# GraphSAGE mean layers and a GCN layer through a dense adjacency matrix

A Trainium2 kernel in raw Bass, and a series of changes to it. Each change is traced through the code, then its result is given.

The edges are scattered into dense adjacency tables in DRAM, and every neighbour sum is a matmul against panels of those tables. Operands are split into a high and a low float32r half: the scalar engine writes the high half, the vector engine the low half, and the tensor engine accumulates their products in the eight PSUM banks of `ps`. The first layer goes through `linear(N0, t)` and `self_turned`, the second multiplies half-size blocks as seven products for each of two weights, and the last adds a GCN step and a residual to the normalised rows. The sync engine issues most loads, and buffers such as `raw_slots`, `fetched`, `late` and the arena are reused between phases. Each engine runs its own fixed order, and counted semaphores such as `w_lo_done`, `h_sum`, `acc_free` and `block_in` order the engines and the reuse of slots and banks.

## The inputs

The reference program's inputs, by name, type and shape:

~~~text
x: float32 [1250, 1024]
src: int32 [20000]
dst: int32 [20000]
L0_gnn_W_self0: float32 [1024, 1024]
L0_gnn_W_neigh0: float32 [1024, 1024]
L0_gnn_b0: float32 [1024]
L0_gnn_W_self1: float32 [1024, 1024]
L0_gnn_W_neigh1: float32 [1024, 1024]
L0_gnn_b1: float32 [1024]
L1_gnn_W: float32 [1024, 1024]
L1_gnn_b: float32 [1024]
~~~

## The kernel

This version passes the check below. Parts that the changes do not touch are left out, as marked.

~~~python
from contextlib import ExitStack
import concourse.bass as bass
from concourse import mybir
P = 128
T = 128
EP = 125
BANK = 512
WINDOW = 48
NO_NODE = 4095
SKIP = 1 << 22
KEY_SHIFT = 2048
EPS = 1e-5
F32 = mybir.dt.float32
F32R = mybir.dt.float32r
I32 = mybir.dt.int32
ACT = mybir.ActivationFunctionType
ALU = mybir.AluOpType
AX_X = mybir.AxisListType.X
def build(nc, x, src, dst, w_self0, w_neigh0, b0, w_self1, w_neigh1, b1, w_gcn, b_gcn, out):
    N, D = x.shape
    E = src.shape[0]
    NT = -(-N // T)
    LAST = N - (NT - 1) * T
    KD = D // P
    EC = E // EP
    GROUPS = NT
    RUN = EC // GROUPS
    HALO = RUN + 2 * WINDOW
    PER = NT * T
    PW = 2 * T
    PANEL = PER * PW
    PSIZE = NT * PW
    CELLS = PER * PER
    PAD_E = E + 2 * WINDOW
    KEY_LOAD, PAIR_KEYS = 1000, 8
    WIDE = 4 * T
    assert D == KD * P and E == EC * EP and EC == GROUPS * RUN and PER * KD == NT * D
    assert N < KEY_SHIFT - 1 and SKIP > CELLS and WIDE == BANK and KD == 8 and NT == 10
    CHUNKS = ((0, 2), (2, 4), (6, 2), (8, 2))
    CHUNKS0 = ((0, 4), (4, 4), (8, 2))
    NEEDS = (3, 7, 9, GROUPS)
    LATE_K = (4, 5, 6, 7, 0, 1, 2, 3)
    BLOCK_ORDER = (6, 4, 5, 7, 0, 1, 2, 3)
    N0, S0, GCN = range(3)
    HALF = NT // 2
    KH = KD // 2
    HD = D // 2
    XOP = HALF * KH * 2 * T
    WOP = KH * 2 * HD
    OPS = NT * D
    PRODUCT_BANKS = ((0, 1, 2, 3, 4), (0, 1, 2, 3, 4), (5, 6, 7, 0, 1), (2, 3, 4, 5, 6), (7, 0, 1, 2, 3), (7, 0, 1, 2, 3), (4, 5, 6, 7, 0))
    assert NT == 2 * HALF and KD == 2 * KH and HALF == 5 and XOP + WOP <= OPS and HD == BANK
    with ExitStack() as ctx:
        def sb(name, shape, dt):
            return ctx.enter_context(nc.sbuf_tensor(name, shape, dt))
        def sem(name):
            return ctx.enter_context(nc.semaphore(name))
        def sems(name, n):
            return [sem(f"{name}{i}") for i in range(n)]
        def dram(name, shape, dt=F32):
            return nc.dram_tensor(name, shape, dt, kind="Internal").ap()
# ... lines 62 to 71 left out
        U_AT, WX_AT, R_AT, E_AT, END = (base + n for n in (0, 81920, 163840, 188416, 197120))
        sb("arena", [P, (END - base) // 4], F32)
        def at(name, shape, dt, offset):
            return nc.alloc_sbuf_tensor_at(name, shape, dt, offset=offset)
        u = at("u", [P, 2, NT, 2, HD], F32R, U_AT)
# ... lines 77 to 84 left out
        key = at("key", [P, GROUPS, HALO], F32, E_AT)
        same_eq = at("same_eq", [P, RUN, WINDOW], F32, E_AT + 4480)
        repeat = at("repeat", [P, 4, RUN], F32, E_AT + 7552)
        pairs = at("pairs", [P, EC], F32, E_AT + 7808)
        late = at("late", [P, 2, D], F32, E_AT)
        spare = [at(f"spare{i}", [P, D], F32, U_AT + (i + 1) * 4 * OPS - 4 * D) for i in range(2)]
        first_rows = at("first_rows", [P, 4, D], F32, U_AT + 8 * D)
        w = wx[:, 0:KD * 2 * D].rearrange("p (k h d) -> p k h d", k=KD, h=2)
        xs = wx[:, KD * 2 * D:2 * OPS].rearrange("p (s k j) -> p s k j", s=2, k=KD)
        ones_r = sb("ones_r", [P, P], F32R)
        bias = sb("bias", [P, D], F32)
        ident = sb("ident", [P, P], F32)
        b0r = sb("b0r", [KD, P], F32)
# ... lines 98 to 117 left out
        rstd = sb("rstd", [P, 2], F32)
        eps = sb("eps", [P, 1], F32)
        scrap_dve = sb("scrap_dve", [P, 1], F32)
        scrap_act = sb("scrap_act", [P, 1], F32)
        ps = ctx.enter_context(nc.psum_tensor("ps", [P, 8, BANK], F32))
        u_flat = u[:, :, :, :, :].rearrange("p a t h d -> p (a t h d)")
        raw_slots = [raw[:, 0, :], raw[:, 1, :], outb[:, 0, :], outb[:, 1, :], late[:, 0, :], late[:, 1, :],
                     *(first_rows[:, i, :] for i in range(4))]
        E_WORDS = GROUPS * HALO
        EDGES_AT, KEYS_AT = 6 * D, 7 * D + BANK
        e_dst = u_flat[:, EDGES_AT:EDGES_AT + E_WORDS].bitcast(I32).rearrange("p (g c) -> p g c", g=GROUPS)
        e_src = u_flat[:, KEYS_AT:KEYS_AT + E_WORDS].bitcast(I32).rearrange("p (g c) -> p g c", g=GROUPS)
        pad_ids = u_flat[0:1, EDGES_AT:EDGES_AT + 4 * WINDOW].bitcast(I32)
        ZERO_RUN = CELLS // P // 4
# ... lines 132 to 134 left out
        def panels_at(region, first, n):
            return region[:, first:first + n * PSIZE].rearrange("p (n k j) -> p k n j", n=n, k=NT)
        m1_panels = [panels_at(wx, OPS + PSIZE * i, n) for i, n in ((0, 1), (1, 2), (0, 1), (2, 1))]
        XT_AT = KD * 2 * D
# ... lines 139 to 150 left out
        def left_part(features, nodes):
            return ht[:, features * KH:(features + 1) * KH, nodes * HALF * T:(nodes + 1) * HALF * T]
        def by_pair(part):
            return part.rearrange("p k (q j) -> p q k j", j=T)
# ... lines 155 to 158 left out
        def product_bank(g, i, p):
            return (PRODUCT_BANKS[i][p] + g) % 8
        def copied(g, i, p):
            return (bank_copied, HALF * (2 * g + i) + p + 1)
        def summed(g, i, p):
            return (combined, HALF * (5 * g + i - 2) + p + 1)
        def yd_of(t):
            first = OPS + 2 * D * t if t < HALF else 2 * D * (t - HALF)
            return wx[:, first:first + 2 * D].rearrange("p (h d) -> p h d", h=2)
        def quarter(buf, j):
            return buf.rearrange("p a d -> p (a d)")[:, j * BANK:j * BANK + WIDE]
        staged = [quarter(outb[:, :, :], j) for j in range(4)]
        fetched = [quarter(xin[:, :, :], j) for j in range(4)]
        g_out = [buf.rearrange("p (n h j) -> p n h j", h=2, j=T)
                 for buf in (outb[:, 0, :], outb[:, 1, :], raw[:, 0, :], dinv_row[:, :, :].rearrange("p a j -> p (a j)"))]
        def by_tile(ap):
            return ap.rearrange("p (n j) -> p n j", j=T)
        def rows(t):
            return LAST if t == NT - 1 else T
        def pair_bank(i):
            return ps[:, 2 * i:2 * i + 2, :].rearrange("p a b -> p (a b)")
        def acc_pair(q, t):
            if q == N0:
                return t % 2
            if q == GCN:
                return (1, 3, 0)[t % 3]
            return (2 * NT + t) % 3
        def acc_index(q, t):
            return {N0: 0, "MEAN1": NT, GCN: 2 * NT}[q] + t
        edges_pad = sem("edges_pad")
        edges_copied = sem("edges_copied")
        edges_in = sem("edges_in")
        pads_set = sem("pads_set")
# ... lines 192 to 207 left out
        same = sem("same")
        batch_ready = sem("batch_ready")
        prescattered = sem("prescattered")
        scattered_in = sems("scattered_in", 4)
        scattered_out = sem("scattered_out")
        x_full = sems("x_full", 2)
        raw_full = sems("raw_full", 10)
        xt_stored = sems("xt_stored", 2)
        xk_full = sems("xk_full", 4)
        xt_full = sems("xt_full", 2)
        m1_full = sems("m1_full", 4)
        p1_full = sems("p1_full", 3)
        m2_full = sems("m2_full", 4)
        s0_stored = sems("s0_stored", 4)
        s0_in = sems("s0_in", 4)
        g_stored = sems("g_stored", 4)
        stored = sems("stored", 2)
        res_full = sems("res_full", 2)
        wt_in = sems("wt_in", 2)
        wt_stored = sems("wt_stored", 2)
        block_in = sems("block_in", 4)
# ... lines 229 to 289 left out
        g_free = sem("g_free")
        s_step = sem("s_step")
        scol_full = sem("scol_full")
        sfac_done = sem("sfac_done")
        r_done = sem("r_done")
        weights = [w_neigh0, w_self0, wt_scr]
        raw_slot, raw_count, loads = {}, {}, [0] * 10
        for l in (N0, S0, GCN):
            for k in range(KD):
                raw_slot[l, k] = 4 + k % 2 if l == GCN else 2 + k if l == N0 and k >= 4 else k % 4
                loads[raw_slot[l, k]] += 1
                raw_count[l, k] = loads[raw_slot[l, k]]
        S0_STEPS = [(c, k) for c in range(3) for k in (LATE_K if c == 2 else range(KD))]
        S0_BLOCKS = [(c, d) for c in range(3) for d in BLOCK_ORDER]
        H_BLOCKS = [(c, d) for c in range(4) for d in range(KD)]
        def s0_bank_free(bank):
            return 2 * KD + BLOCK_ORDER.index(bank) + 1
        def h_bank(m):
            return (4 + m) % 6
        def g_bank(m):
            return (0, 1, 2, 3, 6, 7)[m % 6]
        def node_cols(chunk):
            return min(chunk[1] * T, N - chunk[0] * T)
        def xk_count(i):
            return 16 * (i // 4 + 1 + max(0, i // 4 - 2 * KD // 4 + 1))
        def lines(chunk):
            t0, n = chunk
            return slice(t0 * T, (t0 + n) * T)
        def node_rows(t):
            return slice(t * T, min((t + 1) * T, N))
        def s0_used_by(i):
            return (s0_full, KD * (i // KD + 1)) if i % KD == KD - 1 else (s0_used, (KD - 1) * (i // KD) + i % KD + 1)
        def last_use(k):
            return s0_used_by(2 * KD + LATE_K.index(k))
        def w_row(l, k, h):
            return u_flat[:, (2 * k + h) * D:(2 * k + h + 1) * D] if l == GCN else w[:, k, h, :]
# ... lines 326 to 329 left out
        def _(sp):
            def load_x(t):
                if t >= 2:
                    sp.wait_ge(xt_turned, t - 1)
                sp.dma_start(xin[0:rows(t), t % 2, :], x[node_rows(t), :]).then_inc(x_full[t % 2], 16)
            def load_w(l, k):
                slot = raw_slot[l, k]
                sp.dma_start(raw_slots[slot], weights[l][k * P:(k + 1) * P, :]).then_inc(raw_full[slot], 16)
            def load_panels(table, c, where, full):
                t0, n = CHUNKS[c]
                for i in range(n // 2):
                    p = t0 // 2 + i
                    sp.dma_start(where[:, :, i, :].bitcast(F32), table[p * PANEL:(p + 1) * PANEL, :].rearrange(
                        "(k p j) o -> p k (j o)", p=P, j=PW)).then_inc(full[c], 16)
            def load_tile(t):
                sp.dma_start(g_tile[:, t % 2, :, :].bitcast(F32), xt_scr[t, :, :, :]).then_inc(xt_full[t % 2], 16)
            def load_block(g, r, c):
                i = {(0, 0): (0, 0), (1, 0): (1, 3), (0, 1): (2, 2), (1, 1): (3, 1)}[r, c][g]
                weight = (w_neigh1, w_self1)[g]
                sp.dma_start(blocks[i], weight[r * HD:(r + 1) * HD, c * HD:(c + 1) * HD].rearrange("(k p) j -> p k j", p=P)
                             ).then_inc(block_in[i], 16)
# ... lines 351 to 361 left out
            def load_chunk_1(c):
# ... lines 363 to 366 left out
                else:
                    sp.wait_ge(h_full, KD * (c - 1))
                    sp.wait_ge(dsum_done, sum(n for _, n in CHUNKS[:c - 1]) // 2)
                for b in range(c + 1):
                    sp.wait_ge(scattered_in[b], 16 * RUN * (NEEDS[b] - (NEEDS[b - 1] if b else 0)))
                load_panels(adj_in, c, m1_panels[c], m1_full)
            load_x(0)
            for k in range(5):
                load_w(N0, k)
            load_x(1)
            for k in range(5, KD):
                load_w(N0, k)
            sp.dma_start(b0r[:, :], b0.rearrange("(k p) -> k p", p=P)).then_inc(b0_full, 16)
            for t in range(2, NT):
                load_x(t)
            for k in range(4):
                sp.wait_ge(w_lo_done, KD * S0)
                load_w(S0, k)
            for i, (c, k) in enumerate(S0_STEPS):
                t0, n = CHUNKS0[c]
                if i == 2:
                    for row in range(4, KD):
                        sp.wait_ge(w_lo_done, KD * S0 + row - 3)
                        load_w(S0, row)
                if i == 0:
                    sp.wait_ge(acc_full, acc_index(N0, NT - 2) + 1)
                    sp.wait_ge(xt_stored[0], 16 * NT // 2)
                elif i == 2:
                    sp.wait_ge(acc_full, acc_index(N0, NT - 1) + 1)
                    sp.wait_ge(xt_stored[1], 16 * NT // 2)
                elif i >= 4:
# ... lines 398 to 412 left out
            load_chunk_1(1)
            sp.wait_ge(xt_turned, NT)
            for m, (c, d) in enumerate(H_BLOCKS):
                for i in [S0_BLOCKS.index((b, d)) for b in {0: (0,), 1: (0, 1), 2: (1,), 3: (2,)}[c]]:
                    sp.wait_ge(s0_stored[i % 4], 16 * (i // 4 + 1))
                if m >= 4:
                    sp.wait_ge(h_sum, m - 3)
                sp.dma_start(fetched[m % 4][:, 0:CHUNKS[c][1] * T], s0t_scr[d, :, lines(CHUNKS[c])]).then_inc(s0_in[m % 4], 16)
                if m in (15, 19):
                    load_chunk_1(2 + m // 17)
                if m == 0:
                    load_block(0, 0, 0)
                    sp.dma_start(bias[:, :], b1.rearrange("(a d) -> a d", a=1).broadcast_to([P, D])).then_inc(bias_full, 16)
                if m == 4:
                    sp.wait_ge(batch_ready, GROUPS)
                    load_block(0, 0, 1)
                if m == 24:
                    for j in range(4):
                        sp.wait_ge(s0_stored[j], 16 * 6)
                    load_block(0, 1, 0)
            sp.wait_ge(h_sum, KD * 4)
            load_block(0, 1, 1)
            for i in range(7):
                store_left(i)
                if i >= 3:
                    sp.wait_ge(right_lo, i + 1)
# ... lines 439 to 451 left out
            for t in range(NT):
                if t < 3:
                    sp.wait_ge(right_lo, 11 if t == 0 else 14)
                else:
                    sp.wait_ge(acc_full, acc_index("MEAN1", t - 3) + 1)
                table = adj_in[t // 2 * PANEL:(t // 2 + 1) * PANEL, :].rearrange("(k p j) o -> p k (j o)", p=P, j=PW)
                sp.dma_start(p1_tile[t].bitcast(F32), table[:, :, t % 2 * T:(t % 2 + 1) * T]).then_inc(p1_full[t % 3], 16)
                if t < KD:
                    if t < 2:
                        sp.wait_ge(right_lo, 12)
                    else:
                        sp.wait_ge(wt_stored[t % 2], 16 * (t // 2))
                    sp.dma_start(late[:, t % 2, :], w_gcn[t * P:(t + 1) * P, :]).then_inc(wt_in[t % 2], 16)
            sp.wait_ge(scattered_out, 16 * EC)
            sp.wait_ge(acc_full, acc_index("MEAN1", NT - 2) + 1)
            load_panels(adj_out, 0, m2_panels[0], m2_full)
            sp.wait_ge(stage_sum, NT)
            sp.dma_start(bias[:, :], b_gcn.rearrange("(a d) -> a d", a=1).broadcast_to([P, D])).then_inc(bias_full, 16)
            for s in range(2):
                sp.wait_ge(wt_stored[s], 16 * KD // 2)
            load_w(GCN, 0)
            load_w(GCN, 1)
            sp.wait_ge(acc_full, acc_index("MEAN1", NT - 1) + 1)
            for c in range(1, 4):
                if c == 3:
# ... lines 477 to 479 left out
                for k in {1: (2, 3), 2: (4, 5), 3: (6,)}[c]:
                    sp.wait_ge(w_lo_done, KD * GCN + k - 1)
                    load_w(GCN, k)
            for t in range(NT):
# ... lines 484 to 488 left out
                if t >= 2:
                    sp.wait_ge(acc_full, acc_index(GCN, t - 2) + 1)
                if t in [t0 for t0, n in CHUNKS[1:]]:
                    c = [t0 for t0, n in CHUNKS].index(t)
# ... lines 493 to 495 left out
                if t == 1:
                    sp.wait_ge(w_lo_done, KD * GCN + 6)
                    load_w(GCN, 7)
                    for j in range(4):
# ... lines 500 to 502 left out
                    for s in range(2):
                        sp.wait_ge(stored[s], 16 * NT // 2)
                        sp.dma_start(xin[:, s, :], y_scr[node_rows(s), :]).then_inc(res_full[s], 16)
                if t >= 2:
                    sp.wait_ge(acc_free, acc_index(GCN, t - 2) + 1)
                    sp.dma_start(xin[0:rows(t), t % 2, :], y_scr[node_rows(t), :]).then_inc(res_full[t % 2], 16)
            sp.wait_ge(stored[0], 16 * NT)
            sp.wait_ge(stored[1], 16 * (NT + 1))
# ... lines 511 to 568 left out
        def _(act):
# ... lines 570 to 613 left out
            def store_s0(i):
                c, d = S0_BLOCKS[i]
                act.wait_ge(s0_free, i + 1)
                act.dma_start(s0t_scr[d, :, lines(CHUNKS0[c])], staged[i % 4][:, 0:CHUNKS0[c][1] * T]).then_inc(s0_stored[i % 4], 16)
            act.wait_ge(b0c_ready, 1)
            for i, (c, d) in enumerate(S0_BLOCKS):
                act.wait_ge(s0_full, i + 1)
                if i == 0:
                    act.wait_ge(w_lo_done, KD * (S0 + 1))
                if i >= 4:
                    act.wait_ge(s0_stored[i % 4], 16 * (i // 4))
                width = CHUNKS0[c][1] * T
                nc.scalar.activation(staged[i % 4][:, 0:width], ps[:, d, 0:width], ACT.Identity, bias=b0c[:, d:d + 1]).then_inc(s0_free, 1)
                store_s0(i)
            def u1_high(half, t0):
                act.wait_ge(product, HALF * (13 + half))
                act.wait_ge(*summed(0, 6, HALF - 1))
                if t0 > 0:
                    act.wait_ge(self_added, NT - 1 + half)
                nc.scalar.activation(u[:, half, t0:t0 + HALF, 0, :], u1[:, t0:t0 + HALF, half * HD:(half + 1) * HD], ACT.Copy
                                     ).then_inc(u1_hi_done, 1)
            def left_high(i):
                if i < 2:
                    act.wait_ge(h_done, KD * 2)
                    act.wait_ge(h_full, KD * 3 + KH if i == 0 else KD * 4)
                else:
                    act.wait_ge(product, HALF * (i - 1))
                    act.wait_ge(left_stored[i % 2], 16 * (i // 2))
                if i in (2, 3, 4, 5):
                    act.wait_ge(left_sum, {2: 3, 3: 2, 4: 1, 5: 4}[i])
                elif i == 6:
                    act.wait_ge(h_done, KD * 4)
                    act.wait_ge(pad_zero, 1)
                nc.scalar.activation(left_op[i % 2][:, :, :, 0, :], lefts[i], ACT.Copy).then_inc(left_hi, 1)
            def right_high(n):
                g, i = n // 7, n % 7
                if n < 2:
                    act.wait_ge(h_full, KD * 3 + KH if n == 0 else KD * 4)
                else:
                    act.wait_ge(product, HALF * (n - 1))
                if i in (0, 1, 5):
                    slot = {0: (0, 0), 1: (1, 3), 5: (3, 1)}[i][g]
                    act.wait_ge(block_in[slot], 16 * (g + 1))
                else:
                    act.wait_ge(right_sum, 4 * g + {2: 2, 3: 3, 4: 1, 6: 4}[i])
                nc.scalar.activation(right_op[n % 2][:, :, 0, :], rights[g][i], ACT.Copy).then_inc(right_hi, 1)
            def keep_first(g, p):
# ... lines 661 to 663 left out
                else:
                    act.wait_ge(left_lo, 7)
                nc.scalar.activation(result[g][:, p, HD:D], ps[:, product_bank(g, 0, p), :], ACT.Copy).then_inc(bank_copied, 1)
            def evict_11(g, p):
                act.wait_ge(product, HALF * (7 * g + 1) + p + 1)
                nc.scalar.activation(result[g][:, p, 0:HD], ps[:, product_bank(g, 0, p), :], ACT.Copy).then_inc(bank_copied, 1)
            for m, (c, d) in enumerate(H_BLOCKS):
                act.wait_ge(h_sum, m + 1)
                t0 = CHUNKS[c][0]
                cell = ht[:, d, t0 * T:t0 * T + node_cols(CHUNKS[c])]
                nc.scalar.activation(cell, cell, ACT.Relu).then_inc(h_done, 1)
                if m == 27:
                    act.wait_ge(dscale_step, 1)
                    nc.scalar.activation(dsqrt[:, :], dsum[:, :], ACT.Sqrt).then_inc(dsqrt_done, 1)
                if m == 28:
                    left_high(0)
                if m == 29:
                    right_high(0)
            for n in range(14):
                g, i = n // 7, n % 7
                if n + 1 < 7:
                    left_high(n + 1)
                for p in range(HALF):
# ... lines 687 to 700 left out
            for t in range(NT):
                root(t, t)
                act.wait_ge(norm_done, t + 1)
                act.dma_start(y_scr[node_rows(t), :], outb[0:rows(t), t % 2, :]).then_inc(stored[t % 2], 16)
                if t == 0:
                    act.wait_ge(u1_lo_done, 4)
                nc.scalar.activation(yd_of(t)[:, 0, :], outb[:, t % 2, :], ACT.Copy, scale=dscale[:, t:t + 1]).then_inc(yd_hi_done, 1)
                if 1 <= t <= KD:
                    k = t - 1
                    act.wait_ge(wt_turned, k + 1)
                    nc.scalar.activation(late[:, k % 2, :], pair_bank(3), ACT.Copy).then_inc(wt_copied, 1)
                    act.wait_ge(wt_copied, k + 1)
                    act.dma_start(wt_scr.rearrange("(k p) o -> p k o", p=P)[:, :, k * P:(k + 1) * P],
                                  late[:, k % 2, :].rearrange("p (k o) -> p k o", k=KD)).then_inc(wt_stored[k % 2], 16)
            def store_g(m):
                c, d = H_BLOCKS[m]
# ... lines 717 to 721 left out
            for m, (c, d) in enumerate(H_BLOCKS):
                act.wait_ge(g_full, m + 1)
                if m == 0:
                    act.wait_ge(acc_free, acc_index("MEAN1", NT - 1) + 1)
                    for s in range(2):
                        act.wait_ge(stored[s], 16 * NT // 2)
# ... lines 728 to 739 left out
            for t in range(NT):
                root(t, NT + t)
                s = t % 2
                if t < NT - 1:
                    act.wait_ge(norm_done, NT + t + 1)
                    act.dma_start(out[node_rows(t), :], outb[0:rows(t), s, :]).then_inc(stored[s], 16)
                else:
                    for n in range(2):
                        cols = slice(n * BANK, (n + 1) * BANK)
                        act.wait_ge(norm_done, NT + t + 1 + n)
                        act.dma_start(out[node_rows(t), cols], outb[0:rows(t), s, cols]).then_inc(stored[s], 16)
        @block.vector
        def _(dve):
# ... lines 753 to 814 left out
            def repeats(g):
                STEPS = 9
# ... lines 817 to 904 left out
            def left_low(i):
                dve.wait_ge(left_hi, i + 1)
                nc.vector.tensor_tensor(left_op[i % 2][:, :, :, 1, :], lefts[i], left_op[i % 2][:, :, :, 0, :].bitcast(F32), ALU.subtract
                                        ).then_inc(left_lo, 1)
            def right_low(n):
                dve.wait_ge(right_hi, n + 1)
                nc.vector.tensor_tensor(right_op[n % 2][:, :, 1, :], rights[n // 7][n % 7], right_op[n % 2][:, :, 0, :].bitcast(F32),
                                        ALU.subtract).then_inc(right_lo, 1)
# ... lines 913 to 928 left out
            def right_sums(g, i):
                slots = ((0, 1, 2, 3), (0, 3, 2, 1))[g]
                if i == 0:
                    dve.wait_ge(block_in[slots[0]], 16 * (g + 1))
                    dve.wait_ge(block_in[slots[2]], 16 * (g + 1))
                    nc.vector.tensor_tensor(b12[g], b12[g], b11[g], ALU.subtract).then_inc(right_sum, 1)
                elif i == 1:
                    dve.wait_ge(block_in[slots[3]], 16 * (g + 1))
                    dve.wait_ge(right_sum, 4 * g + 1)
                    if g == 0:
                        dve.wait_ge(h_full, KD * 4)
                    else:
                        dve.wait_ge(left_lo, 7)
                    nc.vector.tensor_tensor(t2[g], b22[g], b12[g], ALU.subtract).then_inc(right_sum, 1)
                elif i == 2:
                    dve.wait_ge(right_sum, 4 * g + 2)
                    dve.wait_ge(right_lo, 7 * g + 1)
                    nc.vector.tensor_tensor(b11[g], t2[g], b11[g], ALU.subtract).then_inc(right_sum, 1)
                else:
                    dve.wait_ge(right_sum, 4 * g + 2)
                    dve.wait_ge(right_lo, 7 * g + 2)
                    nc.vector.tensor_tensor(b21[g], t2[g], b21[g], ALU.subtract).then_inc(right_sum, 1)
            def after_product(g, i, p):
                bank = ps[:, product_bank(g, i, p), :]
                c12, c21, c22 = result[g][:, p, HD:D], result[g][:, HALF + p, 0:HD], result[g][:, HALF + p, HD:D]
                dve.wait_ge(product, HALF * (7 * g + i) + p + 1)
                if i == 2:
                    dve.wait_ge(*copied(g, 0, p))
                    nc.vector.tensor_tensor(c12, bank, c12, ALU.add).then_inc(combined, 1)
                elif i == 3:
                    dve.wait_ge(*summed(g, 2, p))
                    dve.wait_ge(right_lo, 7 * g + 3)
                    dve.wait_ge(right_sum, 4 * g + 4)
                    nc.vector.tensor_tensor(c21, bank, c12, ALU.add).then_inc(combined, 1)
                elif i == 4:
                    dve.wait_ge(*summed(g, 3, p))
                    if g == 0:
                        dve.wait_ge(left_lo, 5)
                    nc.vector.tensor_tensor(c22, bank, c21, ALU.add).then_inc(combined, 1)
                elif i == 5:
                    if g == 1:
                        dve.wait_ge(self_added, p + 1)
                    nc.vector.tensor_tensor(c12, bank, c12, ALU.add).then_inc(combined, 1)
                elif i == 6:
                    if g == 1:
                        dve.wait_ge(self_added, HALF + p + 1)
                    nc.vector.tensor_tensor(c21, c21, bank, ALU.subtract).then_inc(combined, 1)
            def stage_bias(t):
                dve.wait_ge(stage_in[t % 3], 16 * (t // 3 + 1))
                if t == 0:
                    dve.wait_ge(bias_full, 16)
                nc.vector.tensor_tensor(stage[t % 3], stage[t % 3], bias[:, :], ALU.add).then_inc(stage_sum, 1)
            def add_self(t):
                dve.wait_ge(stage_sum, t + 1)
                if t < HALF:
                    dve.wait_ge(*summed(1, 3, t))
                    dve.wait_ge(*copied(1, 1, t))
                else:
                    dve.wait_ge(*summed(1, 4, t - HALF))
                nc.vector.tensor_tensor(s1[:, t, :], s1[:, t, :], stage[t % 3], ALU.add).then_inc(self_added, 1)
            def u1_low(half, t0):
                dve.wait_ge(u1_hi_done, 2 * half + t0 // HALF + 1)
                nc.vector.tensor_tensor(u[:, half, t0:t0 + HALF, 1, :], u1[:, t0:t0 + HALF, half * HD:(half + 1) * HD],
                                        u[:, half, t0:t0 + HALF, 0, :].bitcast(F32), ALU.subtract).then_inc(u1_lo_done, 1)
            for m, (c, d) in enumerate(H_BLOCKS):
# ... lines 994 to 996 left out
                if d == 0:
                    dve.wait_ge(deg_full, c + 1)
                    if c >= 2:
                        dve.wait_ge(dcol_full, c - 1)
                    nc.vector.tensor_scalar(row, ps[:, 6 + c % 2, 0:width], 1.0, None, ALU.max).then_inc(deg_read, 1)
                    dve.wait_ge(deg_read, c + 1)
                    nc.vector.reciprocal(row, row).then_inc(dinv_row_done, 1)
                    dve.wait_ge(dinv_row_done, c + 1)
                cell = ht[:, d, t0 * T:t0 * T + width]
                dve.wait_ge(h_full, m + 1)
                if m == 0:
                    nc.vector.memset(ht[:, :, N:PER], 0.0).then_inc(pad_zero, 1)
                nc.vector.tensor_tensor(cell, ps[:, h_bank(m), 0:width], row, ALU.mult).then_inc(h_free, 1)
                dve.wait_ge(h_free, m + 1)
                dve.wait_ge(s0_in[m % 4], 16 * (m // 4 + 1))
                nc.vector.tensor_tensor(cell, cell, fetched[m % 4][:, 0:width], ALU.add).then_inc(h_sum, 1)
                if 1 <= d <= n // 2:
                    done = t0 // 2 + d
                    nc.vector.tensor_reduce(dpart[:, :], m1_panels[c][:, :, d - 1, :].bitcast(F32), AX_X, ALU.add).then_inc(dsum_part, 1)
                    dve.wait_ge(dsum_part, done)
                    nc.vector.tensor_tensor(dsum[:, :], dsum[:, :], dpart[:, :], ALU.add).then_inc(dsum_done, 1)
                    dve.wait_ge(dsum_done, done)
                    if done == NT // 2:
                        nc.vector.tensor_scalar(dsum[:, :], dsum[:, :], 1.0, None, ALU.add).then_inc(dscale_step, 1)
                if d == 5:
                    dve.wait_ge(dcol_full, c + 1)
                    nc.vector.tensor_copy(dinv[:, t0:t0 + n], ps[:, 6 + c % 2, 0:n]).then_inc(dcol_read, 1)
                if m == 26:
                    right_sums(0, 0)
                elif m == 29:
                    left_low(0)
                elif m == 30:
                    right_low(0)
            dve.wait_ge(pad_zero, 1)
            for n in range(14):
                g, i = n // 7, n % 7
                if n < 6:
                    left_low(n + 1)
                for p in range(HALF):
                    if i >= 2:
                        after_product(g, i, p)
                    if p == 0 and n < 13:
                        right_low(n + 1)
                    if n == 0 and p == 1:
                        for j in range(3):
# ... lines 1042 to 1069 left out
                    elif n == 11 and p == 3:
                        stage_bias(5)
                    elif n == 12 and p in (1, 2, 3):
                        if p > 1:
                            stage_bias(p + 4)
                        add_self(p + 4)
                    elif n == 13 and p < 2:
                        stage_bias(p + 8)
                        add_self(p + 8)
                    elif n == 13 and p >= 3:
                        u1_low(0, (p - 3) * HALF)
            for t0 in (0, HALF):
                u1_low(1, t0)
            for t in range(NT):
                s = t % 2
                z = outb[:, s, :]
                dve.wait_ge(acc_full, acc_index("MEAN1", t) + 1)
                if t >= 2:
                    dve.wait_ge(stored[s], 16 * (t // 2))
                else:
                    dve.wait_ge(right_lo, 14)
                if t < HALF:
                    dve.wait_ge(*summed(1, 5, t))
                else:
                    dve.wait_ge(*summed(1, 6, t - HALF))
                nc.vector.scalar_tensor_tensor(z, pair_bank(acc_pair("MEAN1", t))[:, :], dinv[:, t:t + 1], s1[:, t, :],
                                               ALU.mult, ALU.add).then_inc(acc_free, 1)
                dve.wait_ge(acc_free, acc_index("MEAN1", t) + 1)
                for n in range(2):
                    half_stats(s, n)
# ... lines 1100 to 1139 left out
            for t in range(NT):
# ... lines 1141 to 1153 left out
                if t < NT - 1:
                    dve.wait_ge(acc_full, acc_index(GCN, t) + 1)
                    nc.vector.scalar_tensor_tensor(z, pair_bank(acc_pair(GCN, t))[:, :], dscale[:, t:t + 1], rest,
                                                   ALU.mult, ALU.add).then_inc(acc_free, 1)
                    dve.wait_ge(acc_free, acc_index(GCN, t) + 1)
                    for n in range(2):
                        half_stats(s, n)
# ... lines 1161 to 1171 left out
        def _(pe):
            def turn_tile(t):
                pe.wait_ge(x_full[t % 2], 16 * (t // 2 + 1))
                if t >= 1:
                    pe.wait_ge(xt_lo_done, t)
                for k in range(KD):
                    ins = nc.tensor.transpose(ps[:, 4 + k // 4, k % 4 * T:(k % 4 + 1) * T], xin[:, t % 2, k * P:(k + 1) * P], ident[:, :])
                ins.then_inc(xt_turned, 1)
            def turn_weights(c):
                pe.wait_ge(wt_in[c % 2], 16 * (c // 2 + 1))
                if c == 0:
                    pe.wait_ge(*summed(1, 6, 2))
                else:
                    pe.wait_ge(wt_copied, c)
                for k in range(KD):
                    ins = nc.tensor.transpose(pair_bank(3)[:, k * P:(k + 1) * P], late[:, c % 2, k * P:(k + 1) * P], ident[:, :])
                ins.then_inc(wt_turned, 1)
            def pair_free(q, t):
                if q == N0 and t < 2:
                    return
                if q == "MEAN1" and t < 3:
                    pe.wait_ge(*summed(1, 6, 0 if t == 0 else HALF - 1))
                elif q == GCN and t < 3:
                    pe.wait_ge(g_free, 28 + 2 * t)
                elif q == N0:
                    pe.wait_ge(acc_free, acc_index(q, t - 2) + 1)
                else:
                    pe.wait_ge(acc_free, acc_index(q, t - 3) + 1)
            def linear(q, t):
                if q == N0:
                    pe.wait_ge(xt_hi_done, t + 1)
                else:
                    pe.wait_ge(xt_full[t % 2], 16 * (t // 2 + 1))
                left_tile = xs if q == N0 else g_tile
                pair_free(q, t)
                acc = pair_bank(acc_pair(q, t))
                high = [[(k, 0, 0), (k, 1, 0)] for k in range(KD)]
                low = [[(k, 0, 1)] for k in range(KD)]
                lag = 2 if t == 0 else 0
                steps = sum((high[k] + (low[k - lag] if k >= lag else []) for k in range(KD)), []) + sum(low[KD - lag:], [])
                if q == N0 and t == 0:
                    steps[1:3] = steps[2:0:-1]
                if q == GCN and t == NT - 1:
                    for n in range(2):
                        cols = slice(n * BANK, (n + 1) * BANK)
                        for i, (k, left, right) in enumerate(steps):
                            ins = nc.tensor.matmul(acc[:, cols], left_tile[:, t % 2, k, left * T:(left + 1) * T], w_row(q, k, right)[:, cols],
                                                   start=(i == 0), stop=(i == len(steps) - 1))
                        ins.then_inc(half_full, 1)
                    return
                for i, (k, left, right) in enumerate(steps):
                    if q == N0 and t < NT - 1 and i == (16 if t == 0 else 4):
                        turn_tile(t + 1)
                    if q == N0 and t == 2 and i == 16:
                        pe.wait_ge(bad_ready, 1)
                        nc.tensor.matmul(ps[0:1, 6, 0:1], bad[0:EP, 0:1], ones_nt[0:EP, 0:1], start=True, stop=True).then_inc(bad_summed, 1)
                    if t == 0 and left == 0:
                        pe.wait_ge(w_lo_done if right else w_hi_done, KD * q + k + 1)
                    if q == N0 and (k, left) == (0, 1):
                        pe.wait_ge(xt_lo_done, t + 1)
                    for n in range(2):
                        cols = slice(n * BANK, (n + 1) * BANK)
                        ins = nc.tensor.matmul(acc[:, cols], left_tile[:, t % 2, k, left * T:(left + 1) * T], w_row(q, k, right)[:, cols],
                                               start=(i == 0), stop=(i == len(steps) - 1))
                    if i == len(steps) - 1:
                        ins.then_inc(acc_full, 1)
                    elif t == NT - 1 and right == 1 and q == N0:
                        ins.then_inc(w_used, 1)
            def self_turned():
                for i, (c, k) in enumerate(S0_STEPS):
                    n = CHUNKS0[c][1]
                    width = node_cols(CHUNKS0[c])
                    first, final = i % KD == 0, i % KD == KD - 1
                    pe.wait_ge(xk_full[i % 4], xk_count(i))
                    slot = xs_flat[:, i % 4 * 2 * BANK:i % 4 * 2 * BANK + n * 2 * T]
                    if c < 2:
                        where = [slot.rearrange("p (n h j) -> p n h j", h=2, j=T)[:, :, h, :] for h in range(2)]
                        block_of = [by_tile(ps[:, d, 0:width]) for d in range(KD)]
                    else:
                        where = [slot[:, h * n * T:h * n * T + width] for h in range(2)]
                        block_of = [ps[:, d, 0:width] for d in range(KD)]
                    if c == 0:
                        pe.wait_ge(w_lo_done, KD * S0 + k + 1)
                    for j, d in enumerate(BLOCK_ORDER):
                        if first and c > 0:
                            pe.wait_ge(s0_free, KD * (c - 1) + j + 1)
                        elif first and d < 4:
                            pe.wait_ge(acc_free, acc_index(N0, 8 + d // 2) + 1)
                        for left, right in ((0, 0), (0, 1), (1, 0)):
                            ins = nc.tensor.matmul(block_of[d], w[:, k, left, d * P:(d + 1) * P], where[right],
                                                   start=(first and left + right == 0), stop=(final and left == 1))
                        if final:
                            ins.then_inc(s0_full, 1)
                        elif j == KD - 1:
                            ins.then_inc(s0_used, 1)
# ... lines 1267 to 1367 left out
            def gather(exact):
                for c, (t0, n) in enumerate(CHUNKS):
# ... lines 1370 to 1380 left out
                    if c == 0:
                        pe.wait_ge(acc_free, acc_index("MEAN1", 8) + 1)
                        pe.wait_ge(wt_copied, KD)
                        for k in range(NT):
# ... lines 1385 to 1393 left out
                    if c == 0:
                        pe.wait_ge(acc_free, acc_index("MEAN1", 9) + 1)
                    for i in range(n):
                        ins = nc.tensor.matmul(ps[:, 4, t0 + i:t0 + i + 1], sacc[:, i * T:(i + 1) * T], ones_nt[:, 0:1],
                                               start=True, stop=True)
                    ins.then_inc(scol_full, 1)
            def keep_busy(n):
                for _ in range(n):
                    nc.tensor.matmul(ps[:, 7, :].rearrange("p (a j) -> p a j", j=P), ones_r[:, :],
                                     ones_r[:, :].unsqueeze(1).broadcast_to([P, BANK // P, P]), start=True, stop=True)
            pe.wait_ge(ones_ready, 3)
            keep_busy(9)
            pe.wait_ge(ident_ready, 1)
            turn_tile(0)
            keep_busy(3)
            for t in range(NT):
                linear(N0, t)
                if t == 4:
                    pe.wait_ge(flag_ready, 2)
                    general = pe.value_load(flag[0:1, 0:1], min_val=0, max_val=1)
                if t == 0:
                    pe.wait_ge(b0_full, 16)
                    nc.tensor.transpose(ps[:, 7, 0:KD], b0r[:, :], ident[0:KD, 0:KD]).then_inc(b0_turned, 1)
            self_turned()
            with pe.If(general > 0):
                mean0(True)
            with pe.Else():
                mean0(False)
# ... lines 1422 to 1431 left out
_INS = ["x", "src", "dst", "L0_gnn_W_self0", "L0_gnn_W_neigh0", "L0_gnn_b0", "L0_gnn_W_self1", "L0_gnn_W_neigh1", "L0_gnn_b1",
        "L1_gnn_W", "L1_gnn_b"]
def kernel(**inputs):
# ... lines 1435 to 1440 left out
    for name in _INS:
        a = _np.ascontiguousarray(inputs[name])
        arrays[f"in_{name}"] = a
        args.append(nc.dram_tensor(f"in_{name}", a.shape, _mybir.dt.from_np(a.dtype), kind="ExternalInput").ap())
    shape = inputs["x"].shape
    args.append(nc.dram_tensor("out", shape, _mybir.dt.float32, kind="ExternalOutput").ap())
# ... lines 1447 to 1450 left out
~~~

## The check

Each version is built for the chip and then run in the instruction-level simulator with its race detector on. The run must end, and the outputs must be finite and agree with the reference within bounds. A version can fail by a data race (a PSUM bank conflict among them), a semaphore race, a deadlock, NaN or inf, wrong values, a read of memory that it has not written, or a refusal by the build. The simulator fills memory that was never written with NaN and refuses most reads of bytes that still belong to an earlier tile.

## Change 1, to the kernel above

~~~diff
--- before.py
+++ after.py
@@ -88,7 +88,6 @@
         pairs = at("pairs", [P, EC], F32, E_AT + 7808)
         late = at("late", [P, 2, D], F32, E_AT)
         spare = [at(f"spare{i}", [P, D], F32, U_AT + (i + 1) * 4 * OPS - 4 * D) for i in range(2)]
-        first_rows = at("first_rows", [P, 4, D], F32, U_AT + 8 * D)
         w = wx[:, 0:KD * 2 * D].rearrange("p (k h d) -> p k h d", k=KD, h=2)
         xs = wx[:, KD * 2 * D:2 * OPS].rearrange("p (s k j) -> p s k j", s=2, k=KD)
         ones_r = sb("ones_r", [P, P], F32R)
@@ -121,8 +120,7 @@
         scrap_act = sb("scrap_act", [P, 1], F32)
         ps = ctx.enter_context(nc.psum_tensor("ps", [P, 8, BANK], F32))
         u_flat = u[:, :, :, :, :].rearrange("p a t h d -> p (a t h d)")
-        raw_slots = [raw[:, 0, :], raw[:, 1, :], outb[:, 0, :], outb[:, 1, :], late[:, 0, :], late[:, 1, :],
-                     *(first_rows[:, i, :] for i in range(4))]
+        raw_slots = [raw[:, 0, :], raw[:, 1, :], outb[:, 0, :], outb[:, 1, :], late[:, 0, :], late[:, 1, :]]
         E_WORDS = GROUPS * HALO
         EDGES_AT, KEYS_AT = 6 * D, 7 * D + BANK
         e_dst = u_flat[:, EDGES_AT:EDGES_AT + E_WORDS].bitcast(I32).rearrange("p (g c) -> p g c", g=GROUPS)
@@ -211,7 +209,7 @@
         scattered_in = sems("scattered_in", 4)
         scattered_out = sem("scattered_out")
         x_full = sems("x_full", 2)
-        raw_full = sems("raw_full", 10)
+        raw_full = sems("raw_full", 6)
         xt_stored = sems("xt_stored", 2)
         xk_full = sems("xk_full", 4)
         xt_full = sems("xt_full", 2)
@@ -293,10 +291,10 @@
         sfac_done = sem("sfac_done")
         r_done = sem("r_done")
         weights = [w_neigh0, w_self0, wt_scr]
-        raw_slot, raw_count, loads = {}, {}, [0] * 10
+        raw_slot, raw_count, loads = {}, {}, [0] * 6
         for l in (N0, S0, GCN):
             for k in range(KD):
-                raw_slot[l, k] = 4 + k % 2 if l == GCN else 2 + k if l == N0 and k >= 4 else k % 4
+                raw_slot[l, k] = 4 + k % 2 if l == GCN else k % 4
                 loads[raw_slot[l, k]] += 1
                 raw_count[l, k] = loads[raw_slot[l, k]]
         S0_STEPS = [(c, k) for c in range(3) for k in (LATE_K if c == 2 else range(KD))]
@@ -371,16 +369,17 @@
                     sp.wait_ge(scattered_in[b], 16 * RUN * (NEEDS[b] - (NEEDS[b - 1] if b else 0)))
                 load_panels(adj_in, c, m1_panels[c], m1_full)
             load_x(0)
-            for k in range(5):
+            for k in range(4):
                 load_w(N0, k)
             load_x(1)
-            for k in range(5, KD):
+            for k in range(4, KD):
+                sp.wait_ge(w_lo_done, k - 3)
                 load_w(N0, k)
             sp.dma_start(b0r[:, :], b0.rearrange("(k p) -> k p", p=P)).then_inc(b0_full, 16)
             for t in range(2, NT):
                 load_x(t)
             for k in range(4):
-                sp.wait_ge(w_lo_done, KD * S0)
+                sp.wait_ge(w_lo_done, KD * S0 + k - 3)
                 load_w(S0, k)
             for i, (c, k) in enumerate(S0_STEPS):
                 t0, n = CHUNKS0[c]
@@ -1021,17 +1020,21 @@
                 if d == 5:
                     dve.wait_ge(dcol_full, c + 1)
                     nc.vector.tensor_copy(dinv[:, t0:t0 + n], ps[:, 6 + c % 2, 0:n]).then_inc(dcol_read, 1)
-                if m == 26:
+                if m == 14:
                     right_sums(0, 0)
-                elif m == 29:
+                elif m == 27:
                     left_low(0)
-                elif m == 30:
                     right_low(0)
             dve.wait_ge(pad_zero, 1)
             for n in range(14):
                 g, i = n // 7, n % 7
                 if n < 6:
                     left_low(n + 1)
+                if n == 13:
+                    for t in (8, 9):
+                        stage_bias(t)
+                        add_self(t)
+                        u1_low(0, (t - 8) * HALF)
                 for p in range(HALF):
                     if i >= 2:
                         after_product(g, i, p)
@@ -1397,21 +1400,15 @@
                         ins = nc.tensor.matmul(ps[:, 4, t0 + i:t0 + i + 1], sacc[:, i * T:(i + 1) * T], ones_nt[:, 0:1],
                                                start=True, stop=True)
                     ins.then_inc(scol_full, 1)
-            def keep_busy(n):
-                for _ in range(n):
-                    nc.tensor.matmul(ps[:, 7, :].rearrange("p (a j) -> p a j", j=P), ones_r[:, :],
-                                     ones_r[:, :].unsqueeze(1).broadcast_to([P, BANK // P, P]), start=True, stop=True)
-            pe.wait_ge(ones_ready, 3)
-            keep_busy(9)
             pe.wait_ge(ident_ready, 1)
             turn_tile(0)
-            keep_busy(3)
             for t in range(NT):
                 linear(N0, t)
                 if t == 4:
                     pe.wait_ge(flag_ready, 2)
                     general = pe.value_load(flag[0:1, 0:1], min_val=0, max_val=1)
                 if t == 0:
+                    pe.wait_ge(ones_ready, 3)
                     pe.wait_ge(b0_full, 16)
                     nc.tensor.transpose(ps[:, 7, 0:KD], b0r[:, :], ident[0:KD, 0:KD]).then_inc(b0_turned, 1)
             self_turned()
~~~

This change drops `first_rows` so all layer-0 weight rows rotate through four raw slots, removes `keep_busy`, and moves the vector engine's `right_sums`, `left_low` and `right_low` earlier and adds an earlier run of the tile 8 and 9 steps. Two things are to be checked: whether each load into `raw_slots` follows its slot's last reader, and whether the `left_hi` increment awaited at `m == 27` can arrive without a later `h_sum` increment.

`linear` waits `w_lo_done` ≥ `KD * q + k + 1` before it uses the low half of row `(q, k)`, so that count names that row. `load_w(N0, k)` for k of 4 to 7 fills slot k % 4 after `w_lo_done` ≥ k − 3, the count of row k − 4. `load_w(S0, k)` waits for k + 5, the count of N0 row k + 4. Each load follows the row its slot held.

At `m == 27` the vector engine makes the 28th `h_sum` increment, then enters `left_low(0)` and waits for `left_hi` ≥ 1. The scalar engine still calls `left_high(0)` at `m == 28`, behind `act.wait_ge(h_sum, m + 1)`, which asks for 29. The 29th increment is the vector engine's add for `m == 28`, behind `left_low(0)`. `left_hi` stays 0, `h_sum` stays 28, and the two engines wait on each other.

A second fault lies later: `if n == 13:` handles tiles 8 and 9, and the kept `elif n == 13 and p < 2:` adds their bias and self term again. The `H_BLOCKS` loop stops first.

Verdict: it deadlocks.

Result: the version deadlocked.

~~~text
DeadlockException: Deadlock detected!
simulate(): machine quiescent with 9 timeline(s) still parked — deadlock:
  Core 0: DVE waits for ACT, ACT waits for DVE.
  The program has branches, so an instruction said to be still to come may never run.
  Core 0: DVE is stuck at I-3356 (TensorTensor, kernel.py:906): left_hi (Sem179) is 0 and must be >= 1. ACT I-2317 (Activation, kernel.py:646) would add 1, but comes 2 instructions after I-2314, where ACT is stuck; 6 more instructions would add to it.
  Core 0: ACT is stuck at I-2314 (Activation, kernel.py:673): h_sum (Sem230) is 28 and must be >= 29. DVE I-3363 (TensorTensor, kernel.py:1011) would add 1, but comes 4 instructions after I-3356, where DVE is stuck; 3 more instructions would add to it.
[cut]
~~~

## Change 2, to the kernel above

~~~diff
--- before.py
+++ after.py
@@ -1397,21 +1397,15 @@
                         ins = nc.tensor.matmul(ps[:, 4, t0 + i:t0 + i + 1], sacc[:, i * T:(i + 1) * T], ones_nt[:, 0:1],
                                                start=True, stop=True)
                     ins.then_inc(scol_full, 1)
-            def keep_busy(n):
-                for _ in range(n):
-                    nc.tensor.matmul(ps[:, 7, :].rearrange("p (a j) -> p a j", j=P), ones_r[:, :],
-                                     ones_r[:, :].unsqueeze(1).broadcast_to([P, BANK // P, P]), start=True, stop=True)
-            pe.wait_ge(ones_ready, 3)
-            keep_busy(9)
             pe.wait_ge(ident_ready, 1)
             turn_tile(0)
-            keep_busy(3)
             for t in range(NT):
                 linear(N0, t)
                 if t == 4:
                     pe.wait_ge(flag_ready, 2)
                     general = pe.value_load(flag[0:1, 0:1], min_val=0, max_val=1)
                 if t == 0:
+                    pe.wait_ge(ones_ready, 3)
                     pe.wait_ge(b0_full, 16)
                     nc.tensor.transpose(ps[:, 7, 0:KD], b0r[:, :], ident[0:KD, 0:KD]).then_inc(b0_turned, 1)
             self_turned()
~~~

This change deletes `keep_busy` and its warm-up matmuls, and moves the tensor engine's wait on `ones_ready` to just before the transpose of `b0r`. Two things are to be checked: whether every tensor-engine use of the constants that `ones_ready` counts still comes after that wait, and whether no later access to bank 7 of `ps` depends on what `keep_busy` wrote or ordered there.

Before the moved wait the tensor engine issues `turn_tile(0)` and `linear(N0, 0)`, which contains `turn_tile(1)`. Their operands are `xin`, `ident`, `xs` and `w`, and `ident` keeps its own `pe.wait_ge(ident_ready, 1)` in front. Ahead of `self_turned`, only `keep_busy` read `ones_r` on the tensor engine. The first printed use of `ones_nt` is the `bad` matmul in `linear(N0, 2)`, two tiles after the wait at `t == 0`. In the kernel the wait stood before every tensor-engine instruction, so its producers need nothing from that engine, and moving it closes no circle.

`keep_busy` wrote all 512 columns of bank 7 and carried no `then_inc`, so no count changes. Until `self_turned`, the transposes of x use banks 4 and 5, `linear` uses banks 0 to 3 and the `bad` matmul bank 6. The transpose of `b0r` itself writes the columns `0:KD` of bank 7 on 128 partitions. `self_turned` then opens bank 7 at d = 7 with `start` set over 512 columns; by the Trainium skill's PSUM page that clears the written bits and overwrites. Nothing depends on the deleted products.

Verdict: it passes the check.

Result: the version passed the check.

## Change 3, to the kernel above

~~~diff
--- before.py
+++ after.py
@@ -380,7 +380,7 @@
             for t in range(2, NT):
                 load_x(t)
             for k in range(4):
-                sp.wait_ge(w_lo_done, KD * S0)
+                sp.wait_ge(w_lo_done, KD * S0 + k - 3)
                 load_w(S0, k)
             for i, (c, k) in enumerate(S0_STEPS):
                 t0, n = CHUNKS0[c]
~~~

This change lets the first four `S0` weight loads wait for `w_lo_done` values rising from five to eight, where each waited for eight. Two things are to be checked: whether both readers of the `N0` row in each of `raw_slots` 0 to 3 have finished at the lower count, and whether each `raw_full` count still identifies one load to its waiters.

Row `(N0, k)` for k below 4 sits in slot k, and `linear(N0, 0)` waits for `w_hi_done` and `w_lo_done` ≥ k + 1 for every k up to 7, because each row has a step with `left == 0` for either half. On the sync engine the four loads stand after `load_x(9)`, which waits for `xt_turned` ≥ 8. The eighth increment is `turn_tile(7)`, issued inside `linear(N0, 6)`, after all of `linear(N0, 0)` in the tensor engine's stream. Both splits of all eight N0 rows have therefore finished before the new wait is reached. The new thresholds 5 to 8 also exceed the counts 1 to 4 of the rows being replaced.

Slots 0 to 3 take three loads each: N0 row k, S0 row k and S0 row k + 4, so `raw_count` is 1, 2, 3 and the levels are 16, 32, 48. The second load starts after the first was read. The third waits for `KD * S0 + row - 3`, the low split of the second. One load at a time is in flight on each `raw_full`, so each level belongs to one row.

Verdict: it passes the check.

Result: the version passed the check.

## Change 4, to the kernel above

~~~diff
--- before.py
+++ after.py
@@ -426,10 +426,9 @@
                 if m == 4:
                     sp.wait_ge(batch_ready, GROUPS)
                     load_block(0, 0, 1)
-                if m == 24:
-                    for j in range(4):
-                        sp.wait_ge(s0_stored[j], 16 * 6)
-                    load_block(0, 1, 0)
+            for j in range(4):
+                sp.wait_ge(s0_stored[j], 16 * 6)
+            load_block(0, 1, 0)
             sp.wait_ge(h_sum, KD * 4)
             load_block(0, 1, 1)
             for i in range(7):
@@ -456,12 +455,13 @@
                     sp.wait_ge(acc_full, acc_index("MEAN1", t - 3) + 1)
                 table = adj_in[t // 2 * PANEL:(t // 2 + 1) * PANEL, :].rearrange("(k p j) o -> p k (j o)", p=P, j=PW)
                 sp.dma_start(p1_tile[t].bitcast(F32), table[:, :, t % 2 * T:(t % 2 + 1) * T]).then_inc(p1_full[t % 3], 16)
-                if t < KD:
+                if t < 2 or t >= 4:
+                    k = t if t < 2 else t - 2
                     if t < 2:
                         sp.wait_ge(right_lo, 12)
                     else:
-                        sp.wait_ge(wt_stored[t % 2], 16 * (t // 2))
-                    sp.dma_start(late[:, t % 2, :], w_gcn[t * P:(t + 1) * P, :]).then_inc(wt_in[t % 2], 16)
+                        sp.wait_ge(wt_stored[k % 2], 16 * (k // 2))
+                    sp.dma_start(late[:, k % 2, :], w_gcn[k * P:(k + 1) * P, :]).then_inc(wt_in[k % 2], 16)
             sp.wait_ge(scattered_out, 16 * EC)
             sp.wait_ge(acc_full, acc_index("MEAN1", NT - 2) + 1)
             load_panels(adj_out, 0, m2_panels[0], m2_full)
~~~

This change issues `load_block(0, 1, 0)` after the `H_BLOCKS` loop instead of at `m == 24`, and loads `w_gcn` rows 2 to 7 into `late` two tiles later. Two things are to be checked: whether every reader of `blocks[1]` waits for the later load without blocking it, and whether the shifted `wt_stored` waits can be met without holding back a `p1_tile` that they depend on.

`load_block(0, 1, 0)` fills `blocks[1]` and adds 16 to `block_in[1]`. `right_high(1)` waits for that 16, `right_low(1)` waits for `right_hi` ≥ 2 behind it, and the `b21` sum waits for `right_lo` ≥ 2. The last fetch, m = 31, needs `h_sum` ≥ 28, which the vector engine gives at `m == 27`. Up to there it asks only for blocks 0 and 2, in `right_sums(0, 0)`, and `right_high(0)` at `m == 29` uses block 0. The four `s0_stored` waits at 96 were already met by the fetches with c = 3. No circle forms through block 1.

Rows k are 0 and 1, then t − 2 for t of 4 to 9: all eight. Row k still waits for row k − 2's store, which the scalar engine issues in iteration k − 1 after `norm_done` ≥ k, hence after MEAN1 tile k − 1. The later of the two added predecessors, `p1_tile[k + 2]`, waits for `acc_full` of that same tile k − 1. From t = 5 on, the rows ahead of `p1_tile[t]` go up to t − 3, and their waits on `wt_stored` reach only tile t − 4, already loaded; rows 0 and 1 wait for `right_lo` as before.

Verdict: it passes the check.

Result: the version passed the check.
